# A change to a kernel

A Trainium2 kernel in Tile for eight cores. Each change is traced through the code before it is run; then its result is given, and at the end why.

## The inputs

From the reference program:

~~~python
kernel_name = 'mk_flamingo_gated_d2_seqx_r4_5016f5'
~~~

The reference program's inputs, by name, type and shape, before any split over the cores:

~~~text
x: bfloat16 [8, 256, 512]
ctx_2048: bfloat16 [8, 256, 512]
g_xattn: bfloat16 [2]
g_ffn: bfloat16 [2]
L0_xattn_Wh: bfloat16 [4, 128, 128]
L0_xattn_wg_w: bfloat16 [512, 512]
L0_xattn_wo_w: bfloat16 [512, 512]
L0_xattn_gn_gamma: bfloat16 [512]
L0_xattn_gn_beta: bfloat16 [512]
L0_ffn_W_up: bfloat16 [512, 512]
L0_ffn_W_down: bfloat16 [512, 512]
L0_ffn_W_gate: bfloat16 [8, 512]
L0_ffn_W_expert: bfloat16 [512, 512]
L1_ffn_w_gate: bfloat16 [512, 64]
L1_ffn_w_shared_up: bfloat16 [512, 256]
L1_ffn_w_shared_down: bfloat16 [128, 512]
L1_ffn_w_up: bfloat16 [64, 512, 128]
L1_ffn_w_down: bfloat16 [64, 64, 512]
~~~

## The kernel

This version passes the check below.

~~~python
from contextlib import ExitStack
import ml_dtypes
import numpy as np
import concourse.bass as bass
from concourse import mybir
BF = mybir.dt.bfloat16
HF = mybir.dt.float16
F32 = mybir.dt.float32
ALU = mybir.AluOpType
ACT = mybir.ActivationFunctionType
AX = mybir.AxisListType
NC8 = [list(range(8))]
D = 512
NE = 64
NPAIR = 33
NTANH = 3
GUARD_ENGINES = (mybir.EngineType.PE, mybir.EngineType.Activation, mybir.EngineType.DVE)
SC = float(1.0 / np.sqrt(32.0))
def input_shard_spec():
    return {"x": (None, ("core_a", "core_b", "hbm"), None)}
def _tables():
    S, H = 256, 4
    gam = 1.0 - 2.0 ** (-5.0 - np.arange(H, dtype=np.float64))
    idx = np.arange(S, dtype=np.float64)
    expo = idx[None, :] - idx[:, None]
    Dm = np.where(expo[None] <= 0, gam[:, None, None] ** expo[None], 0.0)
    Dn = Dm / np.sqrt(Dm.sum(-1))[:, None, :]
    Dn = Dn / np.sqrt(128.0)
    dn = np.zeros((8, 128, 256), np.float32)
    for c in range(8):
        dn[c] = Dn[:, 32 * c : 32 * c + 32, :].reshape(128, 256)
    pre = np.zeros((8, 4, 2, 8, 256), np.float32)
    b = np.arange(8)
    for c in range(8):
        for half in range(2):
            bp = 4 * half + np.arange(4)
            for R in range(8):
                m = (bp[:, None] < b[None, :]) | ((bp[:, None] == b[None, :]) & (R < c))
                pre[c, :, half, R, :] = np.repeat(m.astype(np.float32), 32, axis=1)
    p = np.arange(128)
    tri = ((p[:, None] < p[None, :]) & (p[:, None] // 32 == p[None, :] // 32)).astype(np.float32)
    bind = (p[:, None] // 32 == np.arange(4)[None, :]).astype(np.float32)
    return dn, pre, tri, bind
def kernel(tc, ins, outs):
    nc = tc.nc
    V, S, G, PE, SY = nc.vector, nc.scalar, nc.gpsimd, nc.tensor, nc.sync
    dn, pre, tri, bind = _tables()
    bf = ml_dtypes.bfloat16
    dn_d = nc.inline_tensor(dn, name="dn_tab")
    pre_d = nc.inline_tensor(pre.astype(bf), name="pre_tab")
    cst_d = nc.inline_tensor(np.concatenate([np.eye(128, dtype=np.float32), tri, bind], axis=1).astype(bf), name="cst_tab")
    idh_d = nc.inline_tensor(np.eye(128, dtype=np.float16), name="idh_tab")
    pid = nc.sync.partition_id()
    S.preload_act_table_set("natural_log_exp_and_others")
    with ExitStack() as st:
        pool = st.enter_context(tc.sbuf_pool(name="sb", bufs=1))
        work = st.enter_context(tc.sbuf_pool(name="wk", bufs=2))
        ps = st.enter_context(tc.psum_pool(name="ps", bufs=4))
        psu = st.enter_context(tc.psum_pool(name="psu", bufs=2))
        acc = st.enter_context(tc.psum_pool(name="acc", bufs=1))
        dram = st.enter_context(tc.tile_pool(name="dr", bufs=1, space=bass.MemoryType.DRAM))
        stA = st.enter_context(ExitStack())
        pa_ = stA.enter_context(tc.sbuf_pool(name="sba", bufs=1))
        def bank(dt=F32, n=512, name="bk"):
            return ps.tile([128, n], dt, name=name, tag="bk")
        def evac2(out, in_, n):
            V.tensor_copy(out[:, 0 : n // 2], in_[:, 0 : n // 2])
            S.copy(out[:, n // 2 : n], in_[:, n // 2 : n])
        warm = pa_.tile([128, D], BF, name="warm")
        V.memset(warm[:], 0.0)
        def warm_up(n):
            pw_ = bank(name="pwarm")
            for _ in range(n):
                PE.matmul(out=pw_[:], lhsT=warm[:, 0:128], rhs=warm[:], start=True, stop=True)
        cst = pool.tile([128, 260], BF, name="cst")
        idh = pool.tile([128, 128], HF, name="idh")
        xb = pa_.tile([128, 2, D], BF, name="xb")
        ctx = pa_.tile([128, 16, D], BF, name="ctx")
        wh = pa_.tile([128, 4, 128], BF, name="wh")
        wg = pa_.tile([128, 4, D], BF, name="wg")
        wo = pa_.tile([128, 4, D], BF, name="wo")
        wup = pa_.tile([128, 4, D], BF, name="wup")
        wdn = pa_.tile([128, 4, D], BF, name="wdn")
        wex = pa_.tile([128, 4, D], BF, name="wex")
        wgt = pa_.tile([8, D], BF, name="wgt")
        cown = pool.tile([128, 2, D], BF, name="cown")
        dnm = pa_.tile([128, 256], F32, name="dnm")
        prem = pool.tile([4, 2, 8, 256], BF, name="prem")
        gam = pa_.tile([128, D], BF, name="gam")
        bet = pa_.tile([128, D], BF, name="bet")
        gates = pool.tile([128, 4], BF, name="gates")
        wgate1 = pool.tile([128, 4, NE], BF, name="wgate1")
        wsu = pool.tile([128, 4, 256], BF, name="wsu")
        wup1 = pool.tile([128, NE, 4, 128], BF, name="wup1")
        def ktile(w):
            return w[:, :].rearrange("(k p) d -> p k d", p=128)
        def bcast(v, n):
            return v[:].rearrange("(o n) -> o n", o=1).to_broadcast([128, n])
        SY.dma_start(out=xb[:], in_=ins["x"][:, :, :].rearrange("b j d -> (b j) d").rearrange("(t p) d -> p t d", p=128))
        SY.dma_start(out=idh[:], in_=idh_d[:, :])
        SY.dma_start(out=cst[:], in_=cst_d[:, :])
        SY.dma_start(out=wh[:], in_=ins["L0_xattn_Wh"][:, :, :].rearrange("h d e -> d h e"))
        cf = ins["ctx_2048"][:, :, :].rearrange("b s d -> (b s) d").rearrange("(q p) d -> p q d", p=128)
        for i in range(4):
            SY.dma_start(out=ctx[:, 4 * i : 4 * i + 4, :], in_=cf[:, 4 * i : 4 * i + 4, :])
        SY.dma_start(out=dnm[:], in_=dn_d[bass.ds(pid, 1), :, :].rearrange("o p t -> (o p) t"))
        SY.dma_start(out=wg[:], in_=ktile(ins["L0_xattn_wg_w"]))
        SY.dma_start(out=gam[:], in_=bcast(ins["L0_xattn_gn_gamma"], D))
        SY.dma_start(out=bet[:], in_=bcast(ins["L0_xattn_gn_beta"], D))
        SY.dma_start(out=gates[:, 0:2], in_=bcast(ins["g_xattn"], 2))
        SY.dma_start(out=gates[:, 2:4], in_=bcast(ins["g_ffn"], 2))
        SY.dma_start(out=wo[:], in_=ktile(ins["L0_xattn_wo_w"]))
        SY.dma_start(out=wup[:], in_=ktile(ins["L0_ffn_W_up"]))
        SY.dma_start(out=wdn[:], in_=ktile(ins["L0_ffn_W_down"]))
        SY.dma_start(out=wex[:], in_=ktile(ins["L0_ffn_W_expert"]))
        SY.dma_start(out=wgt[:], in_=ins["L0_ffn_W_gate"][:, :])
        for T in range(2):
            SY.dma_start(out=cown[:, T, :], in_=ins["ctx_2048"][4 * T : 4 * T + 4, bass.ds(pid * 32, 32), :])
        SY.dma_start(out=wgate1[:], in_=ins["L1_ffn_w_gate"][:, :].rearrange("(p k) e -> p k e", k=4))
        SY.dma_start(out=prem[:], in_=pre_d[bass.ds(pid, 1), :, :, :, :].rearrange("o b h r t -> (o b) h r t"))
        SY.dma_start(out=wsu[:], in_=ins["L1_ffn_w_shared_up"][:, :].rearrange("(p k) e -> p k e", k=4))
        upv = ins["L1_ffn_w_up"][:, :, :].rearrange("e (p k) h -> p e k h", k=4)
        for i in range(8):
            SY.dma_start(out=wup1[:, 8 * i : 8 * i + 8, :, :], in_=upv[:, 8 * i : 8 * i + 8, :, :])
        ident = cst[:, 0:128]
        trim = cst[:, 128:256]
        bindm = cst[:, 256:260]
        nhalf = pool.tile([128, 2], F32, name="nhalf")
        G.memset(nhalf[:], -0.5)
        one4 = pool.tile([4, 1], BF, name="one4")
        G.memset(one4[:], 1.0)
        warm_up(9)
        epsl = pool.tile([128, 2], F32, name="epsl")
        G.memset(epsl[:, 0:1], 1e-5)
        G.memset(epsl[:, 1:2], 1e-3)
        tg = pool.tile([128, 4], F32, name="tg")
        V.tensor_scalar(out=tg[:], in0=gates[:], scalar1=2.0, scalar2=80.0, op0=ALU.mult, op1=ALU.min)
        S.activation(out=tg[:], in_=tg[:], func=ACT.Exp)
        V.tensor_scalar(out=tg[:], in0=tg[:], scalar1=1.0, scalar2=None, op0=ALU.add)
        V.reciprocal(out=tg[:], in_=tg[:])
        V.tensor_scalar(out=tg[:], in0=tg[:], scalar1=-2.0, scalar2=1.0, op0=ALU.mult, op1=ALU.add)
        def ln_stats(src, eps_col, name, pool_pow=False):
            st6 = work.tile([128, 6], F32, name=name + "s")
            mv = work.tile([128, 2], F32, name=name + "m")
            rs = work.tile([128, 1], F32, name=name + "r")
            V.bn_stats(out=st6[:], in_=src)
            V.bn_aggr(out=mv[:], in_=st6[:])
            if pool_pow:
                V.tensor_scalar(out=rs[:], in0=mv[:, 1:2], scalar1=epsl[:, eps_col : eps_col + 1], scalar2=None, op0=ALU.add)
                G.tensor_tensor(out=rs[:], in0=rs[:], in1=nhalf[:, 0:1], op=ALU.pow)
            else:
                S.activation(out=rs[:], in_=mv[:, 1:2], func=ACT.Ln, bias=epsl[:, eps_col : eps_col + 1])
                S.activation(out=rs[:], in_=rs[:], func=ACT.Exp, scale=-0.5)
            return mv, rs
        def layernorm(src, out, name, pool_pow=False):
            mv, rs = ln_stats(src, 0, name, pool_pow)
            V.tensor_scalar(out=out, in0=src, scalar1=mv[:, 0:1], scalar2=rs[:], op0=ALU.subtract, op1=ALU.mult)
        def transpose_tile(src, dst, strided=False, name="ptt"):
            pt = bank(HF, 1024, name)
            for k in range(4):
                a = src[:, k::4] if strided else src[:, k * 128 : (k + 1) * 128]
                PE.transpose(out=pt[:, k * 128 : k * 128 + 128], in_=a, identity=idh[:])
            evac2(dst.rearrange("p k t -> p (k t)"), pt, 512)
        xf = pa_.tile([128, 2, D], F32, name="xf")
        xT1 = pa_.tile([128, 2, 4, 128], HF, name="xT1")
        for T in range(2):
            xn1 = work.tile([128, D], HF, name="xn")
            layernorm(xb[:, T, :], xn1[:], "l1")
            transpose_tile(xn1, xT1[:, T])
        G.tensor_copy(xf[:], xb[:])
        pw = bank(BF, 1024, "pw")
        whT = pa_.tile([128, 4, 128], BF, name="whT")
        for h in range(4):
            PE.transpose(out=pw[:, h * 128 : h * 128 + 128], in_=wh[:, h, :], identity=ident)
        evac2(whT[:].rearrange("p h e -> p (h e)"), pw, 512)
        pm = bank()
        mh = pa_.tile([128, 4, 128], BF, name="mh")
        for h in range(4):
            PE.matmul(out=pm[:, h * 128 : h * 128 + 128], lhsT=whT[:, h, :], rhs=whT[:, h, :], start=True, stop=True)
        evac2(mh[:].rearrange("p h e -> p (h e)"), pm, 512)
        qT = pa_.tile([128, 4, 256], BF, name="qT")
        for T in range(2):
            pq = bank()
            for h in range(4):
                PE.matmul(out=pq[:, h * 128 : h * 128 + 128], lhsT=mh[:, h, :], rhs=xT1[:, T, h, :], start=True, stop=True)
            V.tensor_copy(qT[:, 0:2, T * 128 : T * 128 + 128], pq[:, 0:256].rearrange("p (h t) -> p h t", h=2))
            S.copy(qT[:, 2:4, T * 128 : T * 128 + 128], pq[:, 256:512].rearrange("p (h t) -> p h t", h=2))
        ctxT = pa_.tile([128, 4, 8, 256], BF, name="ctxT")
        psc = acc.tile([128, 256], F32, name="psc", tag="y0")
        def scores(b):
            for h in range(4):
                PE.matmul(
                    out=psc[32 * h : 32 * h + 32, :], lhsT=qT[:, h, b * 32 : b * 32 + 32], rhs=ctxT[:, h, b, :],
                    start=b == 0, stop=b == 7, tile_position=(0, 32 * h),
                )
        for b in range(8):
            pt = bank(BF, 1024, "ptc")
            for h in range(4):
                for th in range(2):
                    PE.transpose(
                        out=pt[:, h * 256 + th * 128 : h * 256 + th * 128 + 128],
                        in_=ctx[:, 2 * b + th, h * 128 : h * 128 + 128], identity=ident,
                    )
            V.tensor_copy(ctxT[:, 0:2, b, :], pt[:, 0:512].rearrange("p (h t) -> p h t", h=2))
            S.copy(ctxT[:, 2:4, b, :], pt[:, 512:1024].rearrange("p (h t) -> p h t", h=2))
            if b:
                scores(b - 1)
        scores(7)
        am = pa_.tile([128, 256], F32, name="am")
        am1 = pa_.tile([128, 256], F32, name="am1")
        ab = pa_.tile([128, 256], BF, name="ab")
        V.tensor_tensor(out=am[:], in0=psc[:], in1=dnm[:], op=ALU.mult)
        V.tensor_scalar(out=am1[:], in0=am[:], scalar1=1.0, scalar2=None, op0=ALU.max)
        V.scalar_tensor_tensor(out=ab[:], in0=am[:], scalar=-1.0, in1=am1[:], op0=ALU.mult, op1=ALU.max)
        Wg_ = pa_.tile([128, 2, D], HF, name="Wg_")
        Wb_ = pa_.tile([128, 2, D], HF, name="Wb_")
        for T in range(2):
            pg = bank()
            for k in range(4):
                PE.matmul(out=pg[:], lhsT=xT1[:, T, k, :], rhs=wg[:, k, :], start=k == 0, stop=k == 3)
            wr = work.tile([128, D], HF, name="wr")
            S.activation(out=wr[:], in_=pg[:], func=ACT.Relu)
            G.tensor_tensor(out=Wg_[:, T, :], in0=wr[:], in1=gam[:], op=ALU.mult)
            G.tensor_tensor(out=Wb_[:, T, :], in0=wr[:], in1=bet[:], op=ALU.mult)
        pa = bank(BF, 1024, "pa")
        for th in range(2):
            PE.transpose(out=pa[:, th * 128 : th * 128 + 128], in_=ab[:, th * 128 : th * 128 + 128], identity=ident)
        aT = pa_.tile([128, 2, 128], BF, name="aT")
        evac2(aT[:].rearrange("p a b -> p (a b)"), pa, 256)
        oT = pa_.tile([128, 2, 4, 128], BF, name="oT")
        for T in range(2):
            po = bank()
            for h in range(4):
                for b in range(4):
                    for th in range(2):
                        PE.matmul(
                            out=po[:, h * 128 + b * 32 : h * 128 + b * 32 + 32],
                            lhsT=ctx[:, 2 * (4 * T + b) + th, h * 128 : h * 128 + 128], rhs=aT[:, th, h * 32 : h * 32 + 32],
                            start=th == 0, stop=th == 1,
                        )
            evac2(oT[:, T].rearrange("p h t -> p (h t)"), po, 512)
        wupT = pa_.tile([128, 4, D], BF, name="wupT")
        wdnT = pa_.tile([128, 4, D], BF, name="wdnT")
        for src, dst in ((wup, wupT), (wdn, wdnT)):
            for kk in range(2):
                pt = bank(BF, 1024, "ptw")
                for k2 in range(2):
                    for o in range(4):
                        PE.transpose(
                            out=pt[:, k2 * 512 + o * 128 : k2 * 512 + o * 128 + 128],
                            in_=src[:, o, (2 * kk + k2) * 128 : (2 * kk + k2) * 128 + 128], identity=ident,
                        )
                evac2(dst[:, 2 * kk : 2 * kk + 2, :].rearrange("p k o -> p (k o)"), pt, 1024)
        wgtT = pa_.tile([128, 4, 8], BF, name="wgtT")
        pt = bank(BF, 1024, "ptg")
        for k in range(4):
            PE.transpose(out=pt[:, k * 8 : k * 8 + 8], in_=wgt[:, k * 128 : k * 128 + 128], identity=ident[0:8, 0:8])
        S.copy(wgtT[:].rearrange("p k e -> p (k e)"), pt[:, 0:32])
        v1 = pool.tile([128, 4, 8, 33], BF, name="v1")
        G.memset(v1[:, :, :, 32:33], 1.0)
        pt = bank(BF, 1024, "ptv")
        for k in range(4):
            for T in range(2):
                PE.transpose(out=pt[:, k * 256 + T * 128 : k * 256 + T * 128 + 128], in_=cown[:, T, k * 128 : k * 128 + 128], identity=ident)
        for k in range(4):
            S.copy(v1[:, k, :, 0:32], pt[:, k * 256 : k * 256 + 256].rearrange("p (g c) -> p g c", g=8))
        kmax = pool.tile([4, 2], F32, name="kmax")
        for T in range(2):
            sq = work.tile([128, D], BF, name="sq")
            G.tensor_tensor(out=sq[:], in0=cown[:, T, :], in1=cown[:, T, :], op=ALU.mult)
            pn = bank()
            PE.matmul(out=pn[0:4, :], lhsT=bindm, rhs=sq[:], start=True, stop=True)
            V.reduce_max(out=kmax[:, T : T + 1], in_=pn[0:4, :], axis=AX.X)
        wyT = pa_.tile([128, 2, 4, 128], HF, name="wyT")
        x1 = pa_.tile([128, 2, D], F32, name="x1")
        pOs = []
        for T in range(2):
            pO = bank()
            pOs.append(pO)
            for h in range(4):
                PE.matmul(out=pO[:, h * 128 : h * 128 + 128], lhsT=oT[:, T, h, :], rhs=wh[:, h, :], start=True, stop=True)
        wys = []
        for T in range(2):
            mvo, rso = ln_stats(pOs[T][:], 1, "lo")
            nmr = work.tile([128, 1], F32, name="nmr")
            V.scalar_tensor_tensor(out=nmr[:], in0=mvo[:, 0:1], scalar=-1.0, in1=rso[:], op0=ALU.mult, op1=ALU.mult)
            z = work.tile([128, D], HF, name="z")
            S.activation(out=z[:], in_=pOs[T][:], func=ACT.Identity, scale=rso[:], bias=nmr[:])
            wy = work.tile([128, D], HF, name="xn")
            V.tensor_tensor(out=z[:], in0=z[:], in1=Wg_[:, T, :], op=ALU.mult)
            V.tensor_tensor(out=wy[:], in0=z[:], in1=Wb_[:, T, :], op=ALU.add)
            wys.append(wy)
        for T in range(2):
            transpose_tile(wys[T], wyT[:, T])
        for T in range(2):
            p_ = bank()
            for k in range(4):
                PE.matmul(out=p_[:], lhsT=wyT[:, T, k, :], rhs=wo[:, k, :], start=k == 0, stop=k == 3)
            V.scalar_tensor_tensor(out=x1[:, T, :], in0=p_[:], scalar=tg[:, 0:1], in1=xf[:, T, :], op0=ALU.mult, op1=ALU.add)
        xT2 = pa_.tile([128, 2, 4, 128], HF, name="xT2")
        uT = pa_.tile([128, 2, 4, 128], HF, name="uT")
        x2 = pool.tile([128, 2, D], F32, name="x2")
        qb = pool.tile([128, 2, D], HF, name="qb")
        for T in range(2):
            xn2 = work.tile([128, D], HF, name="xn")
            layernorm(x1[:, T, :], xn2[:], "l2")
            transpose_tile(xn2, xT2[:, T])
        for T in range(2):
            pl = bank()
            for k in range(4):
                PE.matmul(out=pl[:, 0:8], lhsT=xT2[:, T, k, :], rhs=wgtT[:, k, :], start=k == 0, stop=k == 3)
            t8 = work.tile([128, 8], F32, name="t8")
            V.max(out=t8[:], in_=pl[:, 0:8])
            e2 = work.tile([128, 1], F32, name="e2")
            V.tensor_tensor(out=e2[:], in0=t8[:, 1:2], in1=t8[:, 0:1], op=ALU.subtract)
            S.activation(out=e2[:], in_=e2[:], func=ACT.Exp)
            r1 = work.tile([128, 1], F32, name="r1")
            V.tensor_scalar(out=r1[:], in0=e2[:], scalar1=1.0, scalar2=None, op0=ALU.add)
            V.reciprocal(out=r1[:], in_=r1[:])
            rw = work.tile([128, 1], F32, name="rw")
            V.scalar_tensor_tensor(out=rw[:], in0=e2[:], scalar=r1[:], in1=r1[:], op0=ALU.mult, op1=ALU.add)
            V.tensor_tensor(out=rw[:], in0=rw[:], in1=tg[:, 2:3], op=ALU.mult)
            pu = bank()
            for o in range(4):
                for k in range(4):
                    PE.matmul(out=pu[:, o * 128 : o * 128 + 128], lhsT=wupT[:, k, o * 128 : o * 128 + 128], rhs=xT2[:, T, k, :], start=k == 0, stop=k == 3)
            pe_ = bank()
            for k in range(4):
                PE.matmul(out=pe_[:], lhsT=xT2[:, T, k, :], rhs=wex[:, k, :], start=k == 0, stop=k == 3)
            ud = uT[:, T].rearrange("p k t -> p (k t)")
            V.tensor_scalar(out=ud[:, 0:256], in0=pu[:, 0:256], scalar1=0.0, scalar2=None, op0=ALU.max)
            S.activation(out=ud[:, 256:512], in_=pu[:, 256:512], func=ACT.Relu)
            V.scalar_tensor_tensor(out=x1[:, T, :], in0=pe_[:], scalar=rw[:], in1=x1[:, T, :], op0=ALU.mult, op1=ALU.add)
            pd = bank()
            for k in range(4):
                PE.matmul(out=pd[:], lhsT=uT[:, T, k, :], rhs=wdnT[:, k, :], start=k == 0, stop=k == 3)
            V.scalar_tensor_tensor(out=x2[:, T, :], in0=pd[:], scalar=tg[:, 2:3], in1=x1[:, T, :], op0=ALU.mult, op1=ALU.add)
            layernorm(x2[:, T, :], qb[:, T, :], "l3", pool_pow=T == 1)
        S.preload_act_table_set("exp_and_others")
        stA.close()
        pb_ = st.enter_context(tc.sbuf_pool(name="sbb", bufs=1, reuse_waits="tile"))
        wdn1 = pb_.tile([128, NPAIR, D], BF, name="wdn1")
        SY.dma_start(out=wdn1[:, 32, :], in_=ins["L1_ffn_w_shared_down"][:, :])
        dnv = ins["L1_ffn_w_down"][:, :, :].rearrange("(j e2) h d -> (e2 h) j d", e2=2)
        for i in range(4):
            SY.dma_start(out=wdn1[:, 8 * i : 8 * i + 8, :], in_=dnv[:, 8 * i : 8 * i + 8, :])
        rT = pb_.tile([128, 2, 4, 128], HF, name="rT")
        x3 = pb_.tile([128, 2, D], F32, name="x3")
        xT4 = pb_.tile([128, 2, 4, 128], HF, name="xT4")
        every = [pb_.tile([4, 8, NE], BF, name="every%d" % T) for T in range(2)]
        gt = [pb_.tile([128, 32, 128], BF, name="gt%d" % T) for T in range(2)]
        hT = [pb_.tile([128, NPAIR, 128], BF, name="hT%d" % T) for T in range(2)]
        fin = [pb_.tile([128, 8, D], BF, name="fin%d" % T) for T in range(2)]
        flags = pool.tile([1, 2], mybir.dt.int32, name="flags")
        def score_bound(T):
            sq = work.tile([128, D], BF, name="sq")
            V.tensor_tensor(out=sq[:], in0=qb[:, T, :], in1=qb[:, T, :], op=ALU.mult)
            pn = bank()
            PE.matmul(out=pn[0:4, :], lhsT=bindm, rhs=sq[:], start=True, stop=True)
            qm = work.tile([4, 2], F32, name="qm")
            V.reduce_max(out=qm[:, 0:1], in_=pn[0:4, :], axis=AX.X)
            pr_ = work.tile([4, 1], BF, name="prd")
            V.tensor_tensor(out=pr_[:], in0=qm[:, 0:1], in1=kmax[:, T : T + 1], op=ALU.mult)
            pf = bank()
            PE.matmul(out=pf[0:1, 0:1], lhsT=pr_[:], rhs=one4[:], start=True, stop=True)
            V.tensor_scalar(out=flags[:, T : T + 1], in0=pf[0:1, 0:1], scalar1=4900.0 * 32.0, scalar2=None, op0=ALU.is_gt)
        def normalise(T, pr):
            for i in range(2):
                prv = pr[i][:, 0:264].rearrange("p (m c) -> p m c", c=33)
                rc = work.tile([128, 8], F32, name="rc")
                V.reciprocal(out=rc[:], in_=prv[:, :, 32])
                V.tensor_tensor(
                    out=rT[:, T, 2 * i : 2 * i + 2, :].rearrange("p m (g c) -> p (m g) c", c=32), in0=prv[:, :, 0:32],
                    in1=rc[:].rearrange("p (m o) -> p m o", o=1).to_broadcast([128, 8, 32]), op=ALU.mult,
                )
        def attend(T, true_max):
            pr = [acc.tile([128, 512], F32, name="pr%d" % i, tag="y%d" % i) for i in range(2)]
            for g4 in range(4):
                sl = slice(32 * g4, 32 * g4 + 32)
                nmb = None
                if true_max:
                    nmb = pb_.tile([128, 4, 128], BF, name="nmb", bufs=1)
                    for mt in range(4):
                        pq = bank()
                        PE.matmul(out=pq[:], lhsT=qb[sl, T, mt * 128 : mt * 128 + 128], rhs=cown[sl, T, :], start=True, stop=True, tile_position=(32 * g4, 0))
                        mx = work.tile([128, 1], F32, name="mx")
                        V.reduce_max(out=mx[:], in_=pq[:], axis=AX.X)
                        V.tensor_scalar(out=mx[:], in0=mx[:], scalar1=-1.0, scalar2=None, op0=ALU.mult)
                        V.tensor_copy(nmb[:, mt, :], mx[:].to_broadcast([128, 128]))
                pT = work.tile([128, 4, D], BF, name="pT")
                for nt in range(4):
                    pk = bank(name="pk")
                    PE.matmul(out=pk[:], lhsT=cown[sl, T, nt * 128 : nt * 128 + 128], rhs=qb[sl, T, :], start=True, stop=not true_max, tile_position=(32 * g4, 0))
                    if true_max:
                        for mt in range(4):
                            PE.matmul(out=pk[:, mt * 128 : mt * 128 + 128], lhsT=nmb[:, mt, :], rhs=ident, start=False, stop=mt == 3)
                    S.activation(out=pT[:, nt, :], in_=pk[:], func=ACT.Exp, scale=SC)
                for mt in range(4):
                    o = (mt % 2) * 132 + g4 * 33
                    for nt in range(4):
                        PE.matmul(out=pr[mt // 2][:, o : o + 33], lhsT=pT[:, nt, mt * 128 : mt * 128 + 128], rhs=v1[:, nt, 4 * T + g4, :], start=nt == 0, stop=nt == 3)
            normalise(T, pr)
        def guard(T):
            rv = nc.values_load(flags[0:1, T : T + 1], engines=GUARD_ENGINES, min_val=0, max_val=1)
            with tc.If(rv > 0):
                attend(T, True)
        for T in range(2):
            score_bound(T)
        def after_attention(T):
            pt = bank(HF, 1024, "ptr")
            for mt in range(4):
                PE.transpose(out=pt[:, mt * 128 : mt * 128 + 128], in_=rT[:, T, mt, :], identity=idh[:])
            V.scalar_tensor_tensor(out=x3[:, T, :], in0=pt[:, 0:512], scalar=tg[:, 1:2], in1=x2[:, T, :], op0=ALU.mult, op1=ALU.add)
            xn4 = work.tile([128, D], HF, name="xn")
            layernorm(x3[:, T, :], xn4[:], "l4", pool_pow=True)
            transpose_tile(xn4, xT4[:, T], strided=True)
        def routing(T):
            pl = bank()
            for k in range(4):
                PE.matmul(out=pl[:, 0:NE], lhsT=xT4[:, T, k, :], rhs=wgate1[:, k, :], start=k == 0, stop=k == 3)
            lgt = work.tile([128, NE], F32, name="lgt")
            V.tensor_copy(lgt[:], pl[:, 0:NE])
            m8 = work.tile([128, 8], F32, name="m8")
            sel = work.tile([128, NE], BF, name="sel")
            V.max(out=m8[:], in_=lgt[:])
            V.tensor_scalar(out=sel[:], in0=lgt[:], scalar1=m8[:, 5:6], scalar2=None, op0=ALU.is_ge)
            pc = bank()
            PE.matmul(out=pc[0:4, 0:NE], lhsT=bindm, rhs=sel[:], start=True, stop=True)
            cnt = work.tile([4, NE], BF, name="cnt")
            V.tensor_copy(cnt[:], pc[0:4, 0:NE])
            with tc.collective(replica_groups=NC8, shared_outs=[every[T][:]], sems=1) as cc:
                (recv,) = cc.sems
                cc.remote_dma_broadcast_einops(every[T][:], cnt[:], remote_sem=recv, repeat="R p f -> S p R f")
                cc.wait_inc(recv, 16, acquire=[every[T][:]])
            sg = work.tile([128, NE], F32, name="sg")
            S.activation(out=sg[:], in_=lgt[:], func=ACT.Tanh, scale=0.5)
            V.scalar_tensor_tensor(out=sg[:], in0=sg[:], scalar=1.0, in1=sel[:], op0=ALU.add, op1=ALU.mult)
            sw = work.tile([128, 1], F32, name="sw")
            V.reduce_sum(out=sw[:], in_=sg[:], axis=AX.X)
            V.reciprocal(out=sw[:], in_=sw[:])
            V.tensor_scalar(out=sg[:], in0=sg[:], scalar1=sw[:], scalar2=None, op0=ALU.mult)
            return sel, sg
        def routing_b(T, sel, sg):
            pp = bank()
            PE.matmul(out=pp[:, 0:NE], lhsT=trim, rhs=sel[:], start=True, stop=False)
            for half in range(T + 1):
                for R in range(8):
                    PE.matmul(
                        out=pp[:, 0:NE], lhsT=prem[:, half, R, T * 128 : T * 128 + 128], rhs=every[half][:, R, :],
                        start=False, stop=half == T and R == 7,
                    )
            wt = work.tile([128, NE], BF, name="wt")
            V.scalar_tensor_tensor(out=wt[:], in0=pp[:, 0:NE], scalar=256.0, in1=sg[:], op0=ALU.is_lt, op1=ALU.mult)
            pt = bank(BF, 1024, "ptw2")
            PE.transpose(out=pt[0:NE, 0:128], in_=wt[:], identity=ident)
            wT = work.tile([NE, 128], BF, name="wT")
            V.tensor_copy(wT[:], pt[0:NE, 0:128])
            wTd = dram.tile([NE, 128], BF, name="wTd%d" % T)
            SY.dma_start(out=wTd[:], in_=wT[:])
            wTv = wTd[:].rearrange("(j e2) t -> e2 j t", e2=2)
            for q in range(2):
                for e2_ in range(2):
                    SY.dma_start(
                        out=gt[T][64 * e2_ : 64 * e2_ + 64, 16 * q : 16 * q + 16, :],
                        in_=wTv[e2_ : e2_ + 1, 16 * q : 16 * q + 16, :].to_broadcast([64, 16, 128]),
                    )
        nup = [0]
        def up_bank():
            nup[0] += 1
            return psu.tile([128, 512], F32, name="pu", tag="up") if nup[0] % 2 else bank(name="pu")
        def gated(T, hs, g_, v_, lo, n, tanh_):
            if tanh_:
                th = pb_.tile([128, 512], F32, name="th", bufs=2)
                S.activation(out=th[lo, 0:n], in_=g_, func=ACT.Tanh, scale=0.5)
                V.scalar_tensor_tensor(out=th[lo, 0:n], in0=th[lo, 0:n], scalar=1.0, in1=g_, op0=ALU.add, op1=ALU.mult)
                V.scalar_tensor_tensor(out=hs, in0=th[lo, 0:n], scalar=0.5, in1=v_, op0=ALU.mult, op1=ALU.mult)
            else:
                sgt = work.tile([128, 512], BF, name="sgt")
                S.activation(out=sgt[lo, 0:n], in_=g_, func=ACT.Silu)
                V.tensor_tensor(out=hs, in0=sgt[lo, 0:n], in1=v_, op=ALU.mult)
        def up_shared(T):
            pu = up_bank()
            for half in range(2):
                for k in range(4):
                    PE.matmul(out=pu[:, half * 128 : half * 128 + 128], lhsT=wsu[:, k, 128 * half : 128 * half + 128], rhs=xT4[:, T, k, :], start=k == 0, stop=k == 3)
            gated(T, hT[T][:, 32, :], pu[:, 128:256], pu[:, 0:128], slice(0, 128), 128, False)
        def up_block(T, jj, tanh_):
            hs = hT[T][:, 4 * jj : 4 * jj + 4, :].rearrange("p j t -> p (j t)")
            for par in range(2):
                lo = slice(64 * par, 64 * par + 64)
                pu = up_bank()
                for a in range(4):
                    e = 2 * (4 * jj + a) + par
                    for k in range(4):
                        PE.matmul(out=pu[:, a * 128 : a * 128 + 128], lhsT=wup1[:, e, k, :], rhs=xT4[:, T, k, :], start=k == 0, stop=k == 3)
                gated(T, hs[lo, :], pu[0:64, :], pu[64:128, :], lo, 512, tanh_)
        def gate_block(T, jj):
            hs = hT[T][:, 4 * jj : 4 * jj + 4, :].rearrange("p j t -> p (j t)")
            G.tensor_tensor(out=hs, in0=hs, in1=gt[T][:, 4 * jj : 4 * jj + 4, :].rearrange("p j t -> p (j t)"), op=ALU.mult)
        def moe_down(T):
            yo = pb_.tile([128, D], BF, name="yo%d" % T)
            py = acc.tile([128, D], F32, name="py", tag="y%d" % T)
            order = [32] + list(range(32))
            for n_, j in enumerate(order):
                PE.matmul(out=py[:], lhsT=hT[T][:, j, :], rhs=wdn1[:, j, :], start=n_ == 0, stop=n_ == 32)
            V.scalar_tensor_tensor(out=yo[:], in0=py[:], scalar=tg[:, 3:4], in1=x3[:, T, :], op0=ALU.mult, op1=ALU.add)
            with tc.collective(replica_groups=NC8, shared_outs=[fin[T][:]], sems=1) as cc:
                (recv,) = cc.sems
                cc.remote_dma_broadcast_einops(fin[T][:], yo[:], remote_sem=recv, repeat="R p f -> S p R f")
                cc.wait_inc(recv, 16, acquire=[fin[T][:]])
            ov = outs[0][:, :, :].rearrange("(t b) (r j) d -> t b j r d", t=2, r=8)
            for b in range(4):
                SY.dma_start(out=ov[T, b], in_=fin[T][32 * b : 32 * b + 32, :, :])
        attend(0, False)
        guard(0)
        after_attention(0)
        ra = [routing(0)]
        attend(1, False)
        for jj in range(NTANH):
            up_block(0, jj, True)
        guard(1)
        after_attention(1)
        ra.append(routing(1))
        routing_b(0, *ra[0])
        up_shared(0)
        for jj in range(NTANH, 8):
            up_block(0, jj, False)
        for jj in range(8):
            gate_block(0, jj)
        routing_b(1, *ra[1])
        moe_down(0)
        up_shared(1)
        for jj in range(8):
            up_block(1, jj, False)
            gate_block(1, jj)
        moe_down(1)
~~~

## The check

Each version is built for the chip and then run in the instruction-level simulator with its race detector on. The run must end, and the outputs must be finite and agree with the reference within bounds. A version can fail by a data race, a semaphore race, a deadlock, NaN or inf, wrong values, a read of memory that it has not written, or a refusal by the build. The simulator fills memory that was never written with NaN and refuses most reads of bytes that still belong to an earlier tile. Tile gives a tile its slot at its first write; tiles of one tag take their slots in the order in which the code first writes them, while other ready work may be reordered; a deadlock over slots is found when the kernel is built. The race detector takes semaphore waits and drains, with what follows from them, as order. Queue order serves between TensorE's matmuls and transposes, except in the row-tile case below; on another engine it does not order a compute instruction's write after an earlier compute instruction's read, whatever the distance. It also counts as data races, when nothing orders them, two engines on one PSUM bank and 32-partition quadrant, reads included; two matmuls from different row tiles of one tiling mode into one bank and quadrant; and two Pool instructions in which different Q7 cores both read or both write the same 16 partitions, the cores being counted from each operand's start partition. A wait on an engine's compute instruction covers its earlier compute instructions. Most reads of SBUF or PSUM bytes last written under another tensor's name are refused, padding included.

## Change 1, to the kernel above

~~~diff
--- before.py
+++ after.py
@@ -13,7 +13,6 @@
 D = 512
 NE = 64
 NPAIR = 33
-NTANH = 3
 GUARD_ENGINES = (mybir.EngineType.PE, mybir.EngineType.Activation, mybir.EngineType.DVE)
 SC = float(1.0 / np.sqrt(32.0))
 def input_shard_spec():
@@ -51,7 +50,7 @@
     cst_d = nc.inline_tensor(np.concatenate([np.eye(128, dtype=np.float32), tri, bind], axis=1).astype(bf), name="cst_tab")
     idh_d = nc.inline_tensor(np.eye(128, dtype=np.float16), name="idh_tab")
     pid = nc.sync.partition_id()
-    S.preload_act_table_set("natural_log_exp_and_others")
+    S.preload_act_table_set("exp_and_others")
     with ExitStack() as st:
         pool = st.enter_context(tc.sbuf_pool(name="sb", bufs=1))
         work = st.enter_context(tc.sbuf_pool(name="wk", bufs=2))
@@ -130,30 +129,23 @@
         one4 = pool.tile([4, 1], BF, name="one4")
         G.memset(one4[:], 1.0)
         warm_up(9)
-        epsl = pool.tile([128, 2], F32, name="epsl")
-        G.memset(epsl[:, 0:1], 1e-5)
-        G.memset(epsl[:, 1:2], 1e-3)
         tg = pool.tile([128, 4], F32, name="tg")
         V.tensor_scalar(out=tg[:], in0=gates[:], scalar1=2.0, scalar2=80.0, op0=ALU.mult, op1=ALU.min)
         S.activation(out=tg[:], in_=tg[:], func=ACT.Exp)
         V.tensor_scalar(out=tg[:], in0=tg[:], scalar1=1.0, scalar2=None, op0=ALU.add)
         V.reciprocal(out=tg[:], in_=tg[:])
         V.tensor_scalar(out=tg[:], in0=tg[:], scalar1=-2.0, scalar2=1.0, op0=ALU.mult, op1=ALU.add)
-        def ln_stats(src, eps_col, name, pool_pow=False):
+        def ln_stats(src, eps, name):
             st6 = work.tile([128, 6], F32, name=name + "s")
             mv = work.tile([128, 2], F32, name=name + "m")
             rs = work.tile([128, 1], F32, name=name + "r")
             V.bn_stats(out=st6[:], in_=src)
             V.bn_aggr(out=mv[:], in_=st6[:])
-            if pool_pow:
-                V.tensor_scalar(out=rs[:], in0=mv[:, 1:2], scalar1=epsl[:, eps_col : eps_col + 1], scalar2=None, op0=ALU.add)
-                G.tensor_tensor(out=rs[:], in0=rs[:], in1=nhalf[:, 0:1], op=ALU.pow)
-            else:
-                S.activation(out=rs[:], in_=mv[:, 1:2], func=ACT.Ln, bias=epsl[:, eps_col : eps_col + 1])
-                S.activation(out=rs[:], in_=rs[:], func=ACT.Exp, scale=-0.5)
+            V.tensor_scalar(out=rs[:], in0=mv[:, 1:2], scalar1=eps, scalar2=None, op0=ALU.add)
+            G.tensor_tensor(out=rs[:], in0=rs[:], in1=nhalf[:, 0:1], op=ALU.pow)
             return mv, rs
-        def layernorm(src, out, name, pool_pow=False):
-            mv, rs = ln_stats(src, 0, name, pool_pow)
+        def layernorm(src, out, name):
+            mv, rs = ln_stats(src, 1e-5, name)
             V.tensor_scalar(out=out, in0=src, scalar1=mv[:, 0:1], scalar2=rs[:], op0=ALU.subtract, op1=ALU.mult)
         def transpose_tile(src, dst, strided=False, name="ptt"):
             pt = bank(HF, 1024, name)
@@ -281,7 +273,7 @@
                 PE.matmul(out=pO[:, h * 128 : h * 128 + 128], lhsT=oT[:, T, h, :], rhs=wh[:, h, :], start=True, stop=True)
         wys = []
         for T in range(2):
-            mvo, rso = ln_stats(pOs[T][:], 1, "lo")
+            mvo, rso = ln_stats(pOs[T][:], 1e-3, "lo")
             nmr = work.tile([128, 1], F32, name="nmr")
             V.scalar_tensor_tensor(out=nmr[:], in0=mvo[:, 0:1], scalar=-1.0, in1=rso[:], op0=ALU.mult, op1=ALU.mult)
             z = work.tile([128, D], HF, name="z")
@@ -335,8 +327,7 @@
             for k in range(4):
                 PE.matmul(out=pd[:], lhsT=uT[:, T, k, :], rhs=wdnT[:, k, :], start=k == 0, stop=k == 3)
             V.scalar_tensor_tensor(out=x2[:, T, :], in0=pd[:], scalar=tg[:, 2:3], in1=x1[:, T, :], op0=ALU.mult, op1=ALU.add)
-            layernorm(x2[:, T, :], qb[:, T, :], "l3", pool_pow=T == 1)
-        S.preload_act_table_set("exp_and_others")
+            layernorm(x2[:, T, :], qb[:, T, :], "l3")
         stA.close()
         pb_ = st.enter_context(tc.sbuf_pool(name="sbb", bufs=1, reuse_waits="tile"))
         wdn1 = pb_.tile([128, NPAIR, D], BF, name="wdn1")
@@ -350,7 +341,6 @@
         every = [pb_.tile([4, 8, NE], BF, name="every%d" % T) for T in range(2)]
         gt = [pb_.tile([128, 32, 128], BF, name="gt%d" % T) for T in range(2)]
         hT = [pb_.tile([128, NPAIR, 128], BF, name="hT%d" % T) for T in range(2)]
-        fin = [pb_.tile([128, 8, D], BF, name="fin%d" % T) for T in range(2)]
         flags = pool.tile([1, 2], mybir.dt.int32, name="flags")
         def score_bound(T):
             sq = work.tile([128, D], BF, name="sq")
@@ -373,37 +363,70 @@
                     out=rT[:, T, 2 * i : 2 * i + 2, :].rearrange("p m (g c) -> p (m g) c", c=32), in0=prv[:, :, 0:32],
                     in1=rc[:].rearrange("p (m o) -> p m o", o=1).to_broadcast([128, 8, 32]), op=ALU.mult,
                 )
-        def attend(T, true_max):
-            pr = [acc.tile([128, 512], F32, name="pr%d" % i, tag="y%d" % i) for i in range(2)]
+        npk = [0]
+        def pk_bank():
+            npk[0] += 1
+            return psu.tile([128, 512], F32, name="pk", tag="up") if npk[0] % 3 == 0 else bank(name="pk")
+        def pr_banks():
+            return [acc.tile([128, 512], F32, name="pr%d" % i, tag="y%d" % i) for i in range(2)]
+        def scoresT(T, g4, nt, nmb=None):
+            sl = slice(32 * g4, 32 * g4 + 32)
+            pk = pk_bank()
+            PE.matmul(out=pk[:], lhsT=cown[sl, T, nt * 128 : nt * 128 + 128], rhs=qb[sl, T, :], start=True, stop=nmb is None, tile_position=(32 * g4, 0))
+            if nmb is not None:
+                for mt in range(4):
+                    PE.matmul(out=pk[:, mt * 128 : mt * 128 + 128], lhsT=nmb[:, mt, :], rhs=ident, start=False, stop=mt == 3)
+            return pk
+        def weighted(T, g4, pT, pr):
+            for mt in range(4):
+                o = (mt % 2) * 132 + g4 * 33
+                for nt in range(4):
+                    PE.matmul(out=pr[mt // 2][:, o : o + 33], lhsT=pT[:, nt, mt * 128 : mt * 128 + 128], rhs=v1[:, nt, 4 * T + g4, :], start=nt == 0, stop=nt == 3)
+        def attend_true_max(T):
+            pr = pr_banks()
             for g4 in range(4):
                 sl = slice(32 * g4, 32 * g4 + 32)
-                nmb = None
-                if true_max:
-                    nmb = pb_.tile([128, 4, 128], BF, name="nmb", bufs=1)
-                    for mt in range(4):
-                        pq = bank()
-                        PE.matmul(out=pq[:], lhsT=qb[sl, T, mt * 128 : mt * 128 + 128], rhs=cown[sl, T, :], start=True, stop=True, tile_position=(32 * g4, 0))
-                        mx = work.tile([128, 1], F32, name="mx")
-                        V.reduce_max(out=mx[:], in_=pq[:], axis=AX.X)
-                        V.tensor_scalar(out=mx[:], in0=mx[:], scalar1=-1.0, scalar2=None, op0=ALU.mult)
-                        V.tensor_copy(nmb[:, mt, :], mx[:].to_broadcast([128, 128]))
+                nmb = pb_.tile([128, 4, 128], BF, name="nmb", bufs=1)
+                for mt in range(4):
+                    pq = bank()
+                    PE.matmul(out=pq[:], lhsT=qb[sl, T, mt * 128 : mt * 128 + 128], rhs=cown[sl, T, :], start=True, stop=True, tile_position=(32 * g4, 0))
+                    mx = work.tile([128, 1], F32, name="mx")
+                    V.reduce_max(out=mx[:], in_=pq[:], axis=AX.X)
+                    V.tensor_scalar(out=mx[:], in0=mx[:], scalar1=-1.0, scalar2=None, op0=ALU.mult)
+                    V.tensor_copy(nmb[:, mt, :], mx[:].to_broadcast([128, 128]))
                 pT = work.tile([128, 4, D], BF, name="pT")
                 for nt in range(4):
-                    pk = bank(name="pk")
-                    PE.matmul(out=pk[:], lhsT=cown[sl, T, nt * 128 : nt * 128 + 128], rhs=qb[sl, T, :], start=True, stop=not true_max, tile_position=(32 * g4, 0))
-                    if true_max:
-                        for mt in range(4):
-                            PE.matmul(out=pk[:, mt * 128 : mt * 128 + 128], lhsT=nmb[:, mt, :], rhs=ident, start=False, stop=mt == 3)
+                    pk = scoresT(T, g4, nt, nmb)
                     S.activation(out=pT[:, nt, :], in_=pk[:], func=ACT.Exp, scale=SC)
-                for mt in range(4):
-                    o = (mt % 2) * 132 + g4 * 33
-                    for nt in range(4):
-                        PE.matmul(out=pr[mt // 2][:, o : o + 33], lhsT=pT[:, nt, mt * 128 : mt * 128 + 128], rhs=v1[:, nt, 4 * T + g4, :], start=nt == 0, stop=nt == 3)
+                weighted(T, g4, pT, pr)
             normalise(T, pr)
         def guard(T):
             rv = nc.values_load(flags[0:1, T : T + 1], engines=GUARD_ENGINES, min_val=0, max_val=1)
             with tc.If(rv > 0):
-                attend(T, True)
+                attend_true_max(T)
+        class Attend:
+            AHEAD = 4
+            def __init__(self, T):
+                self.T, self.pr, self.pk, self.pT, self.n, self.issued = T, None, {}, None, 0, 0
+            def issue(self, upto):
+                while self.issued < min(upto, 16):
+                    self.pk[self.issued] = scoresT(self.T, self.issued // 4, self.issued % 4)
+                    self.issued += 1
+            def run(self, upto):
+                while self.n < upto:
+                    i = self.n
+                    if i % 4 == 0:
+                        self.pT = work.tile([128, 4, D], BF, name="pT")
+                    self.issue(i + 1)
+                    S.activation(out=self.pT[:, i % 4, :], in_=self.pk.pop(i)[:], func=ACT.Exp, scale=SC)
+                    self.issue(i + 1 + self.AHEAD)
+                    if i % 4 == 3:
+                        if self.pr is None:
+                            self.pr = pr_banks()
+                        weighted(self.T, i // 4, self.pT, self.pr)
+                    self.n += 1
+                if upto == 16:
+                    normalise(self.T, self.pr)
         for T in range(2):
             score_bound(T)
         def after_attention(T):
@@ -412,7 +435,7 @@
                 PE.transpose(out=pt[:, mt * 128 : mt * 128 + 128], in_=rT[:, T, mt, :], identity=idh[:])
             V.scalar_tensor_tensor(out=x3[:, T, :], in0=pt[:, 0:512], scalar=tg[:, 1:2], in1=x2[:, T, :], op0=ALU.mult, op1=ALU.add)
             xn4 = work.tile([128, D], HF, name="xn")
-            layernorm(x3[:, T, :], xn4[:], "l4", pool_pow=True)
+            layernorm(x3[:, T, :], xn4[:], "l4")
             transpose_tile(xn4, xT4[:, T], strided=True)
         def routing(T):
             pl = bank()
@@ -433,8 +456,14 @@
                 cc.remote_dma_broadcast_einops(every[T][:], cnt[:], remote_sem=recv, repeat="R p f -> S p R f")
                 cc.wait_inc(recv, 16, acquire=[every[T][:]])
             sg = work.tile([128, NE], F32, name="sg")
-            S.activation(out=sg[:], in_=lgt[:], func=ACT.Tanh, scale=0.5)
-            V.scalar_tensor_tensor(out=sg[:], in0=sg[:], scalar=1.0, in1=sel[:], op0=ALU.add, op1=ALU.mult)
+            if T == 0:
+                S.activation(out=sg[:], in_=lgt[:], func=ACT.Exp, scale=-1.0)
+                V.tensor_scalar(out=sg[:], in0=sg[:], scalar1=1.0, scalar2=None, op0=ALU.add)
+                V.reciprocal(out=sg[:], in_=sg[:])
+                V.tensor_tensor(out=sg[:], in0=sg[:], in1=sel[:], op=ALU.mult)
+            else:
+                S.activation(out=sg[:], in_=lgt[:], func=ACT.Tanh, scale=0.5)
+                V.scalar_tensor_tensor(out=sg[:], in0=sg[:], scalar=1.0, in1=sel[:], op0=ALU.add, op1=ALU.mult)
             sw = work.tile([128, 1], F32, name="sw")
             V.reduce_sum(out=sw[:], in_=sg[:], axis=AX.X)
             V.reciprocal(out=sw[:], in_=sw[:])
@@ -468,23 +497,17 @@
         def up_bank():
             nup[0] += 1
             return psu.tile([128, 512], F32, name="pu", tag="up") if nup[0] % 2 else bank(name="pu")
-        def gated(T, hs, g_, v_, lo, n, tanh_):
-            if tanh_:
-                th = pb_.tile([128, 512], F32, name="th", bufs=2)
-                S.activation(out=th[lo, 0:n], in_=g_, func=ACT.Tanh, scale=0.5)
-                V.scalar_tensor_tensor(out=th[lo, 0:n], in0=th[lo, 0:n], scalar=1.0, in1=g_, op0=ALU.add, op1=ALU.mult)
-                V.scalar_tensor_tensor(out=hs, in0=th[lo, 0:n], scalar=0.5, in1=v_, op0=ALU.mult, op1=ALU.mult)
-            else:
-                sgt = work.tile([128, 512], BF, name="sgt")
-                S.activation(out=sgt[lo, 0:n], in_=g_, func=ACT.Silu)
-                V.tensor_tensor(out=hs, in0=sgt[lo, 0:n], in1=v_, op=ALU.mult)
+        def gated(T, hs, g_, v_, lo, n):
+            sgt = work.tile([128, 512], BF, name="sgt")
+            S.activation(out=sgt[lo, 0:n], in_=g_, func=ACT.Silu)
+            V.tensor_tensor(out=hs, in0=sgt[lo, 0:n], in1=v_, op=ALU.mult)
         def up_shared(T):
             pu = up_bank()
             for half in range(2):
                 for k in range(4):
                     PE.matmul(out=pu[:, half * 128 : half * 128 + 128], lhsT=wsu[:, k, 128 * half : 128 * half + 128], rhs=xT4[:, T, k, :], start=k == 0, stop=k == 3)
-            gated(T, hT[T][:, 32, :], pu[:, 128:256], pu[:, 0:128], slice(0, 128), 128, False)
-        def up_block(T, jj, tanh_):
+            gated(T, hT[T][:, 32, :], pu[:, 128:256], pu[:, 0:128], slice(0, 128), 128)
+        def up_block(T, jj):
             hs = hT[T][:, 4 * jj : 4 * jj + 4, :].rearrange("p j t -> p (j t)")
             for par in range(2):
                 lo = slice(64 * par, 64 * par + 64)
@@ -493,44 +516,46 @@
                     e = 2 * (4 * jj + a) + par
                     for k in range(4):
                         PE.matmul(out=pu[:, a * 128 : a * 128 + 128], lhsT=wup1[:, e, k, :], rhs=xT4[:, T, k, :], start=k == 0, stop=k == 3)
-                gated(T, hs[lo, :], pu[0:64, :], pu[64:128, :], lo, 512, tanh_)
+                gated(T, hs[lo, :], pu[0:64, :], pu[64:128, :], lo, 512)
         def gate_block(T, jj):
             hs = hT[T][:, 4 * jj : 4 * jj + 4, :].rearrange("p j t -> p (j t)")
             G.tensor_tensor(out=hs, in0=hs, in1=gt[T][:, 4 * jj : 4 * jj + 4, :].rearrange("p j t -> p (j t)"), op=ALU.mult)
-        def moe_down(T):
-            yo = pb_.tile([128, D], BF, name="yo%d" % T)
+        ov = outs[0][:, :, :].rearrange("(t b) (r j) d -> t b j r d", t=2, r=8)
+        def moe_down(T, cuts):
             py = acc.tile([128, D], F32, name="py", tag="y%d" % T)
             order = [32] + list(range(32))
-            for n_, j in enumerate(order):
-                PE.matmul(out=py[:], lhsT=hT[T][:, j, :], rhs=wdn1[:, j, :], start=n_ == 0, stop=n_ == 32)
-            V.scalar_tensor_tensor(out=yo[:], in0=py[:], scalar=tg[:, 3:4], in1=x3[:, T, :], op0=ALU.mult, op1=ALU.add)
-            with tc.collective(replica_groups=NC8, shared_outs=[fin[T][:]], sems=1) as cc:
-                (recv,) = cc.sems
-                cc.remote_dma_broadcast_einops(fin[T][:], yo[:], remote_sem=recv, repeat="R p f -> S p R f")
-                cc.wait_inc(recv, 16, acquire=[fin[T][:]])
-            ov = outs[0][:, :, :].rearrange("(t b) (r j) d -> t b j r d", t=2, r=8)
-            for b in range(4):
-                SY.dma_start(out=ov[T, b], in_=fin[T][32 * b : 32 * b + 32, :, :])
-        attend(0, False)
+            for c0, c1 in cuts:
+                for n_, j in enumerate(order):
+                    PE.matmul(out=py[:, c0:c1], lhsT=hT[T][:, j, :], rhs=wdn1[:, j, c0:c1], start=n_ == 0, stop=n_ == 32)
+                w_ = c1 - c0
+                yo = pb_.tile([128, w_], BF, name="yo%d_%d" % (T, c0))
+                fin = pb_.tile([128, 8, w_], BF, name="fin%d_%d" % (T, c0))
+                V.scalar_tensor_tensor(out=yo[:], in0=py[:, c0:c1], scalar=tg[:, 3:4], in1=x3[:, T, c0:c1], op0=ALU.mult, op1=ALU.add)
+                with tc.collective(replica_groups=NC8, shared_outs=[fin[:]], sems=1) as cc:
+                    (recv,) = cc.sems
+                    cc.remote_dma_broadcast_einops(fin[:], yo[:], remote_sem=recv, repeat="R p f -> S p R f")
+                    cc.wait_inc(recv, 16, acquire=[fin[:]])
+                for b in range(4):
+                    (SY, S)[b % 2].dma_start(out=ov[T, b, :, :, c0:c1], in_=fin[32 * b : 32 * b + 32, :, :])
+        a0, a1 = Attend(0), Attend(1)
+        a0.run(16)
+        a1.run(4)
         guard(0)
+        a1.run(16)
         after_attention(0)
         ra = [routing(0)]
-        attend(1, False)
-        for jj in range(NTANH):
-            up_block(0, jj, True)
         guard(1)
         after_attention(1)
         ra.append(routing(1))
         routing_b(0, *ra[0])
         up_shared(0)
-        for jj in range(NTANH, 8):
-            up_block(0, jj, False)
         for jj in range(8):
+            up_block(0, jj)
             gate_block(0, jj)
         routing_b(1, *ra[1])
-        moe_down(0)
+        moe_down(0, [(0, D)])
         up_shared(1)
         for jj in range(8):
-            up_block(1, jj, False)
+            up_block(1, jj)
             gate_block(1, jj)
-        moe_down(1)
+        moe_down(1, [(0, D // 2), (D // 2, D)])
~~~

### Trace

1. The hunks in order.
- `NTANH` goes; the preloaded set becomes `exp_and_others`, and the later preload goes.
- `epsl` goes; `ln_stats(src, eps, name)` always uses an immediate add, then Pool `pow`.
- The layernorm calls lose `pool_pow`; the `fin` list goes.
- `attend` splits into `pk_bank` (tags `bk`, `up`), `pr_banks` (tags `y0`, `y1`), `scoresT`, `weighted`, `attend_true_max` (in the `If`) and the class `Attend` (look-ahead 4).
- `routing(0)` gets a sigmoid through Exp.
- `gated` keeps only the Silu path; `up_block` loses its flag.
- `moe_down(T, cuts)` splits columns, with `yo`, `fin` and one collective per cut; stores alternate SY and S.
- Main order: `a0.run(16)`, `a1.run(4)`, `guard(0)`, `a1.run(16)`, `after_attention(0)`, `routing(0)`, `guard(1)`, and so on.

2. Layernorm. `rs` is written by `V.tensor_scalar(... scalar1=eps ...)` from `mv`, then rewritten by Pool with `nhalf[:, 0:1]`. `nhalf` is memset to -0.5 earlier under the same name. All operands are SBUF, so Pool touches no PSUM. For `lo`, `bn_stats` reads `pOs[T]` in PSUM as its only tensor input, on the Vector engine. The printed lines leave no reader of `epsl`. The Relu, Identity, Exp and Tanh calls have their tables loaded wherever a set switch is needed, since the Trainium skill states that the back end puts a load before every activation needing one. This hunk holds.

3. The look-ahead inside `a0.run(16)`. At i=0, `issue(1)` gives pk 0, Exp reads it, and `issue(5)` gives pk 1..4. At i=1, Exp reads pk 1 and `issue(6)` adds pk 5, so pk 2..5 stay live. At i=15, `issue` stops at 16. With `npk[0] % 3 == 0` sending every third tile to `up`, any four consecutive tiles hold at most 3 of the 4 `bk` slots and at most 2 of the 2 `up` slots. At i=3, `pr_banks()` makes two tiles, first written by `weighted`. `normalise(0, pr)` at the end is their last reader. Can this stall on its own? No: each new pk follows the Exp that frees an older one, and `y0` was last used by `psc`, read long before. After the run `npk` is 16.

4. `a1.run(4)`. i=0: pk 0 is npk 17, then pk 1..4 are npk 18..21. i=1: pk 5 is npk 22. i=2: pk 6 is 23. i=3: Exp reads pk 3, `issue(8)` adds pk 7 as npk 24, and `if self.pr is None: self.pr = pr_banks()` runs. `weighted(1, 0, pT, pr)` then writes both `pr` tiles, group 0 only. On return, Exp has consumed pk 0..3. Still unread are pk 4..7: npk 21 (`up`), 22 (`bk`), 23 (`bk`), 24 (`up`). Both `up` slots are therefore occupied. `y0` and `y1` also belong to T=1's `pr`, because `acc` has `bufs=1`. `self.n` is 4 and `normalise` has not been reached.

5. What does `guard(0)` need now? It traces `attend_true_max(0)` whether or not the branch is taken at run time. That body begins `pr = pr_banks()`, with the same tags `y0` and `y1`, first written by `weighted(T, g4, pT, pr)` at g4=0. One slot per tag exists, held by T=1's `pr`. Its release needs all its accessors: the `weighted` calls for groups 1..3 and `normalise(1, pr)`. All of these are in `a1.run(16)`, after `guard(0)`.

6. Could the rest of `a1` be moved ahead of the `If`, as independent ready work? `a1`'s group 1 needs a new tile of tag `pT` in `work` (`bufs=2`), first written by the Exp at i=4. The `If` body first writes four `pT` tiles earlier in the code, and tiles of one tag are first written in code order. So the Exp at i=4 must follow the `If`'s fourth `pT`. The `If`'s third `pT` needs a slot from the two before it, which means its group 0 `weighted` must read its first `pT`, and that matmul needs `y0`. The chain closes: `If` group 0 `weighted` waits for `y0`; `y0` waits for `normalise(1)`; that waits for `a1` group 1's `pT`; that waits for the `If`'s `pT` tiles. No reordering opens it. An `If` is also scheduled as one unit, so its middle cannot be interleaved with `a1`.

7. The `up` tag gives a second cycle. In the `If` at g4=0, nt=0 and nt=1 take npk 25 and 26 (`bk`), and the two free `bk` slots suffice. nt=2 takes npk 27, so `up`. Both `up` slots hold `a1`'s pk 4 and pk 7, whose only readers are the Exps at i=4 and i=7, barred until after the `If`'s `pT` tiles as in step 6. The `If`'s pk at nt=2 cannot be written.

8. Does the old order have this shape? There `attend(0, False)` ends in `normalise`, then `guard(0)`, and `attend(1, False)` begins only afterwards, so no `pr` or pk tile is live across a guard. The overlap is new. `guard(1)`, after `a1.run(16)`, finds `y0`, `y1` and every pk read; it does not repeat the fault.

9. Remaining places, `routing(0)`: `sg` is 1/(1+exp(-l)), then times `sel`. The tanh form gives twice that, and the factor cancels in the division by `sw`. Logits of normalised rows leave Exp in range unless the weights are huge.

10. `moe_down(1, ...)`: two column groups go into one `py` bank, the second with `start=True` after the first has ended. The Trainium skill says that flag clears bits and not data over the bank, so columns 0..255 survive. The second group's matmuls against the first group's Vector read are the same PSUM tensor on two engines, which Tile serialises. `fin1_0` and `fin1_256` are 4096 B each per partition, equal in sum to the old `fin1`; `th` is gone, so space does not grow. The store shapes are 32 x 8 x 256 on both sides. This part is sound.

11. Weighing. The layernorm, sigmoid and column cuts hold. The one fault is `a1.run(4)` placed before `guard(0)`, leaving `y0`/`y1` and both `up` slots held by tiles whose remaining readers follow the `If`. Both cycles come from slot counts and code order, on every schedule and whatever `flags` says. The forecast is a slot deadlock found when the kernel is built, before any simulation.

Verdict before the run: it deadlocks (chance of passing: 4 in 100).

### Result

The version deadlocked.

~~~text
concourse.bass_interp.DeadlockException: Deadlock detected!
Tile bk_994 (needed by I-990, BassTileConditionalBlock from kernel.py::405) is waiting for a slot of tag 'bk' (without tag= or offset=, a tile's tag is its name) of pool 'ps' (bufs=4); only 2 of that tag's slots are held (by pk_952, pk_955), but this control-flow block can't start until as many are free as its body uses.
If the tiles on a line above must be live at the same time, raise bufs= for their tag or give some of them another tag.
Core 0, ins I-1280, InstActivation from kernel.py::421 deadlocked waiting for instruction I-1235, InstActivation from kernel.py::400 to start in instruction I-1280
Core 0, ins I-1282, InstMatmult from kernel.py::375 deadlocked waiting for instruction I-1251, InstMatmult from kernel.py::375 to start in instruction I-1282
Core 0, ins I-1283, InstActivation from kernel.py::421 deadlocked waiting for instruction I-1235, InstActivation from kernel.py::400 to start in instruction I-1283
Core 0, ins I-1285, InstMatmult from kernel.py::375 deadlocked waiting for instruction I-1244, InstMatmult from kernel.py::375 to start in instruction I-1285
Core 0, ins I-1292, InstMatmult from kernel.py::384 deadlocked waiting for instruction I-1280, InstActivation from kernel.py::421 to complete in instruction I-1292
Core 0, ins I-1293, InstMatmult from kernel.py::384 deadlocked waiting for instruction I-1283, Ins
~~~

## Trying a fix

Steps 4 to 6 found it. pk_952 and pk_955 are step 4's two unread `bk` tiles; conditional I-990 needs all four `bk` slots free, so step 7's two free ones do not suffice. Activation I-1280 waits for the `If`'s I-1235. `guard(0)` must follow `a1`'s last readers; the message is cut.

~~~diff
--- before.py
+++ after.py
@@ -541,6 +541,6 @@
         a0.run(16)
         a1.run(4)
+        a1.run(16)
         guard(0)
-        a1.run(16)
         after_attention(0)
         ra = [routing(0)]
~~~

At `guard(0)` every `pk`, `pT` and `pr` tile of both passes now has its last reader earlier in the code, as at `guard(1)`, so the block can obtain all its slots. `rT` for T=0 is still rewritten before `after_attention(0)` reads it. No tile or byte is added. The remaining risk is a fault hidden by the build stop, in the two-cut `moe_down` collectives or their stores from `S`; the trace finds those sound. Chance of passing: 87 in 100.

The patched version passed the check.

The run confirms that with `a1.run(16)` ahead of `guard(0)` the build succeeds and the check passes; it was not run on a chip. The patch cures the fault: both passes have read their tiles before the block. It gives up the look-ahead across `guard(0)` and keeps it inside each pass; `issue` stops at 16, so no pass issues tiles of the other. The try's "must" is too strict: with `guard(0)` ahead of `a1.run(4)`, no tile of `a1` would be live across the block either; that order was not run. `guard(1)` needed no mending. The other hunks passed together, none tested alone. That `pk_952` and `pk_955` are step 4's tiles is likely, not printed.

## Why change 1 failed

The message states the rule: a control-flow block cannot start until as many slots of a tag are free as its body uses. It is stricter than a count made tile by tile inside the body.

In the earlier kernel `attend(0, False)` finished before `guard(0)` and `attend(1, False)` began later, so no pk tile was live across it.

On a chip. The build stops while the instructions are being ordered, so no program exists and nothing reaches a chip.

The trace in hindsight. Steps 4 and 6 decided it: tiles of `a1` hold slots across the block, and the shared `pT` tag keeps their Exps behind it.

Step 7 is false where it says "the two free `bk` slots suffice": exactly two were held, so two were free, and the block still could not start. `bk` is the tag that the message names.

Step 6's `y0` cycle and step 7's `up` cycle follow from the code, but the printed message names neither; as separate faults they were not run. The patched version has neither, since `normalise` of T=1 and the Exps that read the `up` tiles come before the block. The hunks of steps 9 and 10 passed the check in the patched version, together with the rest.

To carry over. When tiles are live across a Tile `If`, as with software look-ahead, count for each pool tag the slots held by tiles that the block's body does not use and whose readers come after it and cannot be scheduled ahead of it, and compare the rest with the tiles of that tag that the body uses (at most `bufs`), since with fewer the block cannot start.
